# Patch attention, a linear recurrent scan and a routed expert feed-forward network

A Trainium2 kernel in raw Bass, and a series of changes to it. Each change is traced through the code, then its result is given.

The kernel first runs 32 units of two images each through patch attention: the tensor engine forms queries, keys, values and projections in PSUM (`ring` and `qp`), the vector engine makes the key and value products, gpsimd sums pixels and weighs scores, and the scalar engine takes means, squares and copies. Input units rotate through four slots of `x`, loaded by the sync engine. The projected tokens then pass through a recurrent scan and through 16 iterations of a four-expert network whose routes and expert biases are held as a rounded high part plus a residue in `route`, `exact` and `b3_low`. Those late buffers reuse SBUF bytes freed when the allocation block of `prodv` and `rows` closed. Each engine runs its own instruction stream, and counted semaphores alone order the engines.

## The inputs

The reference program's inputs, by name, type and shape:

~~~text
x: float32 [64, 64, 64, 64]
L0_tok_ln_q_w: float32 [64]
L0_tok_ln_q_b: float32 [64]
L0_tok_Wq: float32 [64, 64]
L0_tok_ln_kv_w: float32 [64]
L0_tok_ln_kv_b: float32 [64]
L0_tok_Wkv: float32 [128, 64]
L0_tok_proj_w: float32 [64, 64]
L0_tok_proj_b: float32 [64]
L0_attn_a: float32 [64]
L0_attn_W_B: float32 [64, 64]
L0_attn_b_B: float32 [64]
L0_attn_W_C: float32 [64, 64]
L0_attn_b_C: float32 [64]
L0_attn_W_D: float32 [64, 64]
L0_attn_b_D: float32 [64]
L0_ffn_sW1: float32 [64, 64]
L0_ffn_sb1: float32 [64]
L0_ffn_sW2: float32 [64, 128]
L0_ffn_sb2: float32 [128]
L0_ffn_sW3: float32 [128, 64]
L0_ffn_sb3: float32 [64]
L0_ffn_eW1: float32 [4, 64, 128]
L0_ffn_eb1: float32 [4, 128]
L0_ffn_eW2: float32 [4, 128, 64]
L0_ffn_eb2: float32 [4, 64]
L0_ffn_eW3: float32 [4, 64, 64]
L0_ffn_eb3: float32 [4, 64]
L0_ffn_gW: float32 [64, 4]
L0_ffn_gb: float32 [4]
~~~

## The kernel

This version passes the check below. Parts that the changes do not touch are left out, as marked.

~~~python
from contextlib import ExitStack
import numpy as np
import concourse.bass as bass
from concourse import mybir
ALU = mybir.AluOpType
ACT = mybir.ActivationFunctionType
AX = mybir.AxisListType
F32 = mybir.dt.float32
F32R = mybir.dt.float32r
P = 128
B, C, H, W = 64, 64, 64, 64
S = 4
N_PIX = S * S
HEADS = 8
D = C // HEADS
HW = (H // S) * (W // S)
PAIRS = B // 2
UNITS = PAIRS
PX = H * W
PT = HW // 2
CH = 512
NC = PX // 2 // CH
G32 = HW // 8
E = 4
NF = 4
DT = 1.0 / HW
L = 16
NCK = HW // L
EPS = 1e-5
ITERS = PAIRS // 2
G = 2 * HW // P
K_ONES, K_CEN, K_EYE, K_IND, K_AVG, K_UP, K_EPS, K_SEL, K_END = 0, 128, 256, 384, 448, 512, 528, 529, 1041
V_LNQW, V_LNQB, V_LNKW, V_LNKB, V_PROJB, V_A, V_BB, V_BC, V_BD, N_VEC = range(10)
T_RAW, T_PROJ, T_VEC, T_END = 0, 384, 512, 512 + N_VEC
R_SSM, R_EW1, R_SW1, R_B3, R_SW2, R_GW, R_SW3, R_EW2, R_EW3, R_GB, R_EB, R_CC, R_END = (
    0, 384, 896, 1088, 1216, 1344, 1376, 1440, 1696, 1824, 1828, 1837, 1901)
H_B3, H_SEL, H_ONES, H_END = 0, P, 5 * P, 6 * P
LOW = 32
N_ROUTE = LOW + 2 * E
SV_A, SV_S, SV_NM, SV_F, SV_FB, SV_CD, SV_NS, SV_G, N_SV = range(9)
N_COEFS = 17 + 4 * 4
HP = PAIRS * HW // 2
HS = HP // L
N_PIECE = HP // CH
Q = HS // 2
N_BLOCK, STEPS = 4, L // 4
STORE = 16
VALUE_ORDER = (0, 2, 1, 3)
N_PRE = 4
N_SUM = N_PIX - N_PRE
N_RES = 4
# ... lines 52 to 73 left out
def build(nc, t):
    ctx = ExitStack()
    with ctx:
        def sb(name, *shape):
            return ctx.enter_context(nc.sbuf_tensor("sb_" + name, list(shape), F32))
        def sem(name):
            return ctx.enter_context(nc.semaphore(name))
        ring = [ctx.enter_context(nc.psum_tensor(f"ring{i}", [P, 2, CH], F32)) for i in range(2)]
        qp = ctx.enter_context(nc.psum_tensor("qp", [P, 2, CH], F32))
        bank_sq = ctx.enter_context(nc.psum_tensor("bank_sq", [P, CH], F32))
        bank_ms = ctx.enter_context(nc.psum_tensor("bank_ms", [P, CH], F32))
# ... lines 85 to 109 left out
        sv = sb("sv", P, N_SV)
        cz = sb("cz", P, L + 1, 2)
        cv = sb("cv", P, L + 1, 2)
        cacc = sb("cacc", P, 2, L // 2, 2)
        far = sb("far", P, 2, 3, 2)
        with (nc.sbuf_tensor("sb_prodv", [P, 2, N_PIX, PT], F32) as prodv,
              nc.sbuf_tensor("sb_rows", [P, 2 * NC, N_PIX // 2, G32], F32) as rows):
            pass
        exact = ctx.enter_context(nc.sbuf_tensor("sb_exact", [P, H_END], F32R))
        b3_low = ctx.enter_context(nc.sbuf_tensor("sb_b3_low", [P, P], F32R))
        route = ctx.enter_context(nc.sbuf_tensor("sb_route", [P, CH], F32R))
        parts_q = ctx.enter_context(nc.sbuf_tensor("sb_parts_q", [P, 2, CH], F32R))
        raw = tok_w[:, T_RAW:T_PROJ]
        projw = tok_w[:, T_PROJ:T_VEC]
        vecs = tok_w[:, T_VEC:T_END]
        wssm = rest_w[:, R_SSM:R_EW1].rearrange("p (a n) -> p a n", a=3)
        ew1 = rest_w[:, R_EW1:R_SW1].rearrange("p (e n) -> p e n", e=E)
        sw1 = rest_w[:, R_SW1:R_SW1 + P]
        b3 = rest_w[:, R_B3:R_SW2]
        sw2 = rest_w[:, R_SW2:R_GW]
        gw = rest_w[:, R_GW:R_SW3]
# ... lines 131 to 136 left out
        def vec(n):
            return vecs[:, n:n + 1]
# ... lines 139 to 143 left out
        def ind(b):
            return const[:, K_IND + 32 * b:K_IND + 32 * b + 32]
        def avg(b):
            return const[:, K_AVG + 32 * b:K_AVG + 32 * b + 32]
# ... lines 148 to 238 left out
        taken = [sem(f"taken{r}") for r in range(6)]
        sum_mm = sem("sum_mm")
        sum_taken = sem("sum_taken")
        weights_rounded = sem("weights_rounded")
        weights_split = sem("weights_split")
        squares_high = sem("squares_high")
        squares_split = sem("squares_split")
        routing_high = sem("routing_high")
        routing_low = sem("routing_low")
        route_cleared = sem("route_cleared")
        out_rows_mm = sem("out_rows_mm")
        out_squared = sem("out_squared")
        out_square_sum = sem("out_square_sum")
        out_log_ready = sem("out_log_ready")
        out_rstd_ready = sem("out_rstd_ready")
        out_ready = sem("out_ready")
        stored = [sem(f"stored{i}") for i in range(2)]
        def count(value):
            return max(value, 0) if isinstance(value, int) else value
        def pipeline(eng, step, total):
            lead, tail = NF, NF
            for n in range(lead):
                step(n, n % NF)
            with eng.Fori(1, (total - tail) // NF) as k:
                for m in range(NF):
                    step(k * NF + m, m)
            for n in range(total - tail, total):
                step(n, n % NF)
# ... lines 267 to 305 left out
        vin = xsq[:, 3 * CH:4 * CH]
        def at(j):
            return slice(j * HS, (j + 1) * HS)
        def piece(n, size=CH):
            return slice(n * size, (n + 1) * size)
# ... lines 311 to 318 left out
        def tokens_of(g):
            return slice((g % 2) * HS + (g // 2) * P, (g % 2) * HS + (g // 2 + 1) * P)
# ... lines 321 to 323 left out
        RING, SIDE = 4, 2
# ... lines 325 to 350 left out
        def wait_made(eng, *use):
            eng.wait_ge(ring_mm, order[use] + 1)
        def wait_taken(eng, *use):
            bank, earlier = place[use]
            eng.wait_ge(taken[bank], earlier + 1)
# ... lines 356 to 374 left out
        def relu_expert2(eng, i, n):
            if i >= 1:
                wait_taken(eng, "spread", i - 1, n)
            relu(eng, h2e[:, n % 2, n // 2], ebias[:, 4 + n // 2:5 + n // 2], "expert2", i, n)
        def x_count(u, m):
            return (u - m) * 8 + (16 if m == 0 else 32)
        def first_patch_sums(eng, b):
# ... lines 382 to 384 left out
            done = [first_sums] * 4 if b == 0 else [sum8_ready, sum4_ready, sum2_ready, patch_summed]
            eng.wait_ge(*((x_first_half, 16) if b == 0 else (x_in[0], 16)))
            eng.tensor_tensor(own[:, :, :], pix[:, :, 0:8], pix[:, :, 8:16], ALU.add).then_inc(done[0], 1)
            eng.wait_ge(done[0], 1)
            eng.tensor_tensor(own[:, :, 0:4], own[:, :, 0:4], own[:, :, 4:8], ALU.add).then_inc(done[1], 1)
            eng.wait_ge(done[1], 2 if b == 0 else 1)
            eng.tensor_tensor(own[:, :, 0:2], own[:, :, 0:2], own[:, :, 2:4], ALU.add).then_inc(done[2], 1)
            eng.wait_ge(done[2], 3 if b == 0 else 1)
            eng.tensor_tensor(sum16[:, b * PT:(b + 1) * PT].rearrange("p (a i) -> p a i", i=G32), own[:, :, 0], own[:, :, 1],
                              ALU.add).then_inc(done[3], 1)
# ... lines 395 to 399 left out
        def patch_sums_rest(eng, u):
# ... lines 401 to 406 left out
            eng.tensor_tensor(sum16[:, :].rearrange("p (a i) -> p a i", i=G32), rows[:, :, 0], rows[:, :, 1],
                              ALU.add).then_inc(patch_summed, 1)
        def by_group(a):
            return a.rearrange("p (a f k) -> p a f k", a=2, f=2)
        def in_order(a):
            return a.rearrange("p (f a k) -> p a f k", a=2, f=2)
        block = ctx.enter_context(nc.Block())
        @block.sync
        def _(sp):
            def load(u):
                m = u % NF
                for b in range(2):
                    sp.dma_start(x[:, m, b].rearrange("p c n -> p (c n)"),
                                 t["x"][u][:, b * (PX // 2):(b + 1) * (PX // 2)]
                                 ).then_inc(x_first_half if isinstance(u, int) and u == 0 and b == 0 else x_in[m], 16)
            def load_chunks(u, first):
                m = u % NF
                sp.wait_ge(values_mm, (u - NF) * NC + 2 * (first + 1))
                sp.dma_start(x[:, m, :, first::2, :], t["x"][u].rearrange("p (b c n) -> p b c n", b=2, c=NC)[:, :, first::2, :]
                             ).then_inc(x_in[m], 16)
            def spread_weights(u):
                sp.wait_ge(weights_ready, u + 1)
                for k in range(0, NC, 2):
                    sp.wait_ge(values_weighted, count(NC * (u - 1) + k + 2))
                    for i in range(2):
                        for c in VALUE_ORDER[k:k + 2]:
                            sp.dma_start(wbc[:, c, i, :],
                                         wgt[32 * c + i:32 * c + 32:2, None, :].to_broadcast([16, D, CH])
                                         ).then_inc(weights_spread[c], 16)
            sp.dma_start(tok_w[:, :], t["tok_w"]).then_inc(tok_in, 16)
            sp.dma_start(const[:, 0:K_SEL], t["const"][:, 0:K_SEL]).then_inc(const_in, 16)
            load(0)
            for u in range(1, NF):
                load(u)
            sp.dma_start(rest_w[:, :], t["rest_w"]).then_inc(rest_in, 16)
            sp.dma_start(const[:, K_SEL:K_END], t["const"][:, K_SEL:K_END]).then_inc(select_in, 16)
            spread_weights(0)
            for n in range(UNITS):
                if n + NF < UNITS:
                    load_chunks(n + NF, 0)
                if n + 1 < UNITS:
                    spread_weights(n + 1)
                if n + NF < UNITS:
                    load_chunks(n + NF, 1)
            def store(i, p):
                sp.wait_ge(out_ready, i + 1)
                sp.dma_start(t["out"][i], out_t[:, p].rearrange("p a n -> p (a n)")).then_inc(stored[p], 16)
            with sp.Fori(0, ITERS // 2) as k:
                for p in range(2):
                    store(2 * k + p, p)
            for p in range(2):
                sp.wait_ge(stored[p], STORE * (ITERS // 2))
        @block.gpsimd
        def _(pool):
# ... lines 461 to 464 left out
            def shift_scores(u):
                pool.wait_ge(score_max_ready, u + 1)
                pool.tensor_tensor(scores_of(score), scores_of(score), by_patch(smx), ALU.subtract).then_inc(scores_shifted, 1)
            def weigh_scores(u):
                pool.wait_ge(scores_exp, u + 1)
                for c in range(NC):
                    pool.wait_ge(weights_spread[c], 32 * u)
                pool.tensor_tensor(wgt[:, :], score[:, :], rstd[:, :], ALU.mult).then_inc(weights_raw, 1)
            def norm_scores(u):
                pool.wait_ge(weights_raw, u + 1)
                pool.wait_ge(inverse_sum_ready, u + 1)
                pool.tensor_tensor(scores_of(wgt), scores_of(wgt), by_patch(srz), ALU.mult).then_inc(weights_ready, 1)
            def add_pixels(u, k):
                c = VALUE_ORDER[k]
                pool.wait_ge(values_weighted, NC * u + k + 1)
                part = prodv[:, :, :, G32 * c:G32 * (c + 1)]
                pool.tensor_tensor(part[:, :, N_SUM - N_PRE:N_SUM], part[:, :, N_SUM - N_PRE:N_SUM], part[:, :, N_SUM:N_PIX],
                                   ALU.add).then_inc(pixels_added, 1)
# ... lines 483 to 487 left out
            def step(n, m):
                nxt = not isinstance(n, int) or n + 1 < UNITS
                nxt2 = not isinstance(n, int) or n + 2 < UNITS
                if nxt2:
                    patch_sums_first(pool, n + 2, (m + 2) % NF)
                    patch_sums_rest(pool, n + 2)
                if nxt:
                    shift_scores(n + 1)
                add_pixels(n, 0)
                if nxt:
                    weigh_scores(n + 1)
                add_pixels(n, 1)
                if nxt:
                    norm_scores(n + 1)
                add_pixels(n, 2)
                add_pixels(n, 3)
            pipeline(pool, step, UNITS)
            pool.wait_ge(rest_in, 16)
            pool.wait_ge(projected_mm, UNITS)
            pool.tensor_copy(exact[:, H_B3:H_SEL], b3).then_inc(weights_rounded, 1)
            pool.wait_ge(select_in, 16)
            pool.tensor_copy(exact[:, H_SEL:H_ONES], const[:, K_SEL:K_END]).then_inc(weights_rounded, 1)
            pool.tensor_copy(exact[:, H_ONES:H_END], const[:, K_ONES:K_CEN]).then_inc(weights_rounded, 1)
            pool.memset(route[:, :].bitcast(F32), 0.0).then_inc(route_cleared, 1)
            pool.wait_ge(weights_rounded, 3)
            pool.tensor_tensor(b3_low[:, :], b3, exact[:, H_B3:H_SEL].bitcast(F32), ALU.subtract).then_inc(weights_split, 1)
            def split_squares(i):
                if i > 1:
                    pool.wait_ge(gates_shifted, i)
                pool.wait_ge(centred_squared, i + 1)
                pool.wait_ge(norm_variance_mm, i)
                pool.tensor_tensor(parts_q[:, 0, :], sq3, one.to_broadcast([P, CH]), ALU.mult).then_inc(squares_high, 1)
                pool.wait_ge(squares_high, i)
                pool.tensor_tensor(parts_q[:, 1, :], sq3, parts_q[:, 0, :].bitcast(F32), ALU.subtract).then_inc(squares_split, 1)
            for i in range(1, ITERS):
                split_squares(i)
        @block.scalar
        def _(act):
            act.preload_act_table_set("natural_log_exp_and_others")
            def take_means(u, m):
                act.wait_ge(patch_summed, u + 1)
                if isinstance(u, int) and u == 0:
                    act.wait_ge(first_sums, 4)
                act.activation(means[:, m, 0, :], sum16[:, :], ACT.Copy, scale=1.0 / N_PIX).then_inc(mean_taken, 1)
                act.activation(means[:, m, 1, :], sum16[:, :], ACT.Square, scale=1.0 / N_PIX).then_inc(mean_taken, 1)
            def q_square(u):
# ... lines 534 to 542 left out
            def query(u, m):
                act.wait_ge(q_scaled, u + 1)
                act.wait_ge(keys_times_q, count(NC * u - NC))
                act.activation(qbuf[:, m % 2], qraw[:, :, :], ACT.Identity,
                               scale=float(C) ** -0.5, bias=bqkv[:, 0:1]).then_inc(q_ready, 1)
            def squares(u, m, b):
                if isinstance(u, int) and u == 0:
                    act.wait_ge(*((x_first_half, 16) if b == 0 else (x_in[0], 16)))
                elif b == 0:
                    act.wait_ge(x_in[m], x_count(u, m))
# ... lines 553 to 568 left out
            act.wait_ge(setup_mm, 1)
            act.activation(wqkv[:, :, :].rearrange("p a n -> p (a n)"), banks[0][:, 0:3 * P], ACT.Copy).then_inc(weights_centred, 1)
            squares(0, 0, 0)
            squares(0, 0, 1)
# ... lines 573 to 588 left out
            def scale_out():
# ... lines 590 to 592 left out
                for o, dst in enumerate((out_z, out_v)):
                    for j in range(L):
                        act.activation(dst[:, j], out_mat, ACT.Copy, scale=cz[:, j + 1, o:o + 1]).then_inc(scaled_out, 1)
            def forcing(h):
                act.wait_ge(coefs, N_COEFS)
# ... lines 598 to 625 left out
            def norm_sq(i):
                act.wait_ge(centred_mm, i + 1)
                act.wait_ge(norm_variance_mm, i)
                act.wait_ge(squares_split, count(i - 1))
                act.activation(sq3, bank_cen[:, :], ACT.Square).then_inc(centred_squared, 1)
# ... lines 631 to 647 left out
            def norm_rstd(i):
                act.wait_ge(norm_variance_mm, i + 1)
                act.wait_ge(normed_ready, i)
                act.activation(ln3, bank_var[:, :], ACT.Ln, bias=eps).then_inc(norm_log_ready, 1)
                act.wait_ge(norm_log_ready, i + 1)
                act.activation(ln3, ln3, ACT.Exp, scale=-0.5).then_inc(norm_rstd_ready, 1)
            def out_sq(i):
                act.wait_ge(out_rows_mm, i + 1)
                act.wait_ge(out_square_sum, i)
                act.activation(ysq, bank_base[:, :], ACT.Square).then_inc(out_squared, 1)
            def out_rstd(i):
                act.wait_ge(out_square_sum, i + 1)
# ... lines 660 to 663 left out
            def copy_logits(i):
                act.wait_ge(logits_mm, i + 1)
                act.wait_ge(logits_turned, i)
                act.activation(lg_rows, bank_var[:, 0:P], ACT.Copy).then_inc(logits_copied, 1)
            def exp_logits(i):
                act.wait_ge(logits_shifted, i + 1)
                act.activation(lgx, lgx, ACT.Exp).then_inc(logits_exp, 1)
            def exp_gates(i):
                act.wait_ge(gates_shifted, i + 1)
                act.activation(pick, pick, ACT.Exp).then_inc(gates_exp, 1)
            norm_rstd(0)
            act.preload_act_table(ACT.Silu)
            act.wait_ge(gelu_ready, 2 * N_PIECE)
            silu(1, 0)
            copy_logits(0)
            relu_shared1(act, 0)
            silu(1, 1)
            relu_expert1(act, 0, 0, 0)
            norm_sq(1)
            silu(1, 2)
# ... lines 684 to 690 left out
            for i in range(ITERS + 2):
                live, ahead, behind = i < ITERS, i + 1 < ITERS, i >= 2
                if i > 0:
                    if live:
                        copy_logits(i)
                        relu_shared1(act, i)
                    if ahead:
                        norm_sq(i + 1)
                    if live:
                        exp_logits(i)
                    if behind:
                        out_sq(i - 2)
                    if live:
                        relu_expert1(act, i, 0, 0)
                        relu_expert1(act, i, 1, 0)
                        exp_gates(i)
                        relu_expert1(act, i, 2, 0)
                        relu_expert1(act, i, 3, 0)
                        relu_shared2(act, i, 0)
                    if ahead:
                        norm_rstd(i + 1)
                if live:
                    for n in range(2):
                        relu_expert2(act, i, n)
                if behind:
                    out_rstd(i - 2)
                if live:
                    for n in range(2, 4):
                        relu_expert2(act, i, n)
                    act.wait_ge(routing_turned, i + 1)
                    act.activation(in_order(route[0:2 * E, :]), by_group(bank_base[0:2 * E, :]), ACT.Copy).then_inc(routing_high, 1)
        @block.tensor
        def _(pe):
            pe.wait_ge(const_in, 16)
            pe.wait_ge(weights_scaled, 3)
            pe.matmul(banks[0][:, 0:3 * P], centre, scaled[:, :],
                      start=True, stop=True).then_inc(setup_mm, 1)
            pe.matmul(banks[1][:, 0:1], raw[:, 0 * P:1 * P], vec(V_LNQB), start=True, stop=True)
            pe.matmul(banks[1][:, 1:2], raw[:, 2 * P:3 * P], vec(V_LNKB), start=True, stop=True).then_inc(setup_mm, 1)
            pe.wait_ge(biases_ready, 2)
            pe.matmul(banks[2][:, 0:1], projw[:, :], bqkv[:, 1:2], start=True, stop=True).then_inc(setup_mm, 1)
            pe.wait_ge(weights_centred, 1)
            def query(u, m):
                pe.wait_ge(mean_taken, 2 * u + 2)
                pe.wait_ge(q_scaled, u)
                pe.wait_ge(tokens_ready, count(u - 2))
                pe.wait_ge(weights_centred, 1)
                for half in range(2):
                    at = slice(half * PT, (half + 1) * PT)
                    out = slice(C * half, C * half + C)
                    for i in range(2):
                        pix = means[C * i:C * i + C, m, :, at]
                        mm = pe.matmul(qp[out, i, 0:2 * PT], image_block(ones64, i), pix, start=True, stop=True)
                for half in range(2):
                    at = slice(half * PT, (half + 1) * PT)
                    out = slice(C * half, C * half + C)
                    for i in range(2):
                        mm = pe.matmul(qp[out, i, 2 * PT:3 * PT], image_block(wqkv[:, 0, :], i),
                                       means[C * i:C * i + C, m, 0, at], start=True, stop=True)
                mm.then_inc(query_mm, 1)
# ... lines 751 to 754 left out
            def pixel_means(u, m):
                pe.wait_ge(x_in[m], x_count(u, m))
                pe.wait_ge(scores_scaled, u)
                for b in range(2):
                    mm = head_sums(bank_ms, avg(b), b, [x[:, m, b, c] for c in range(NC)])
                mm.then_inc(pixel_mean_mm, 1)
            def pixel_squares(u, m):
                pe.wait_ge(pixels_squared, 2 * u + 2)
                pe.wait_ge(variance_ready, u)
                for b in range(2):
                    mm = head_sums(bank_sq, avg(b), b, [xsq[:, (b * NC + c) * CH:(b * NC + c + 1) * CH] for c in range(NC)])
                mm.then_inc(pixel_square_mm, 1)
            def scores(u):
                pe.wait_ge(keys_times_q, NC * u + NC)
                pe.wait_ge(mean_squared, u + 1)
                for i in range(2):
                    mm = head_sums(bank_ms, ind(i), i, [prodk[:, c, i] for c in range(NC)])
                mm.then_inc(scores_mm, 1)
# ... lines 773 to 778 left out
            def keys(u, m, c):
                if c >= 2:
                    pe.wait_ge(keys_times_q, NC * u + c - 1)
                elif u <= 1:
                    pe.wait_ge(keys_times_q, count(NC * u - 1 + c))
                else:
                    pe.wait_ge(values_weighted, NC * (u - 2) + 3 + c)
                pe.wait_ge(weights_centred, 1)
                quarter(c % 2, c, wqkv[:, 1, :], m).then_inc(keys_mm, 1)
            def values(u, m, k):
                if k >= 2:
                    pe.wait_ge(values_weighted, NC * u + k - 1)
                elif u == UNITS - 1:
                    pe.wait_ge(values_weighted, NC * u - 1 + k)
                else:
                    pe.wait_ge(keys_times_q, NC * (u + 1) + 3 + k)
                pe.wait_ge(weights_centred, 1)
                quarter(k % 2, VALUE_ORDER[k], wqkv[:, 2, :], m).then_inc(values_mm, 1)
            def project(u, lo, hi):
                if lo == 0:
                    pe.wait_ge(values_weighted, NC * u + NC)
                    pe.wait_ge(tokens_ready, u)
                    pe.wait_ge(q_scaled, min(u + 3, UNITS))
                    pe.wait_ge(weights_scaled, 4)
                if hi == N_SUM:
                    pe.wait_ge(pixels_added, NC * u + NC)
                for n in range(lo, hi):
                    for i in range(2):
                        for half in range(2):
                            rows_of = slice(C * half, C * half + C)
                            mm = pe.matmul(qp[C * i:C * i + C, half, 3 * PT:4 * PT], image_block(projw, half),
                                           prodv[rows_of, i, n, :], start=(n == 0), stop=(n == N_SUM - 1))
                if hi == N_SUM:
                    mm.then_inc(projected_mm, 1)
# ... lines 813 to 835 left out
            pixel_means(1, 1)
            pixel_squares(1, 1)
            def step(n, m):
                prev, nxt, nxt2 = n >= 1, n + 1 < UNITS, n + 2 < UNITS
                m1, m2 = (m + 1) % NF, (m + 2) % NF
                if nxt:
                    keys(n + 1, m1, 0)
                    keys(n + 1, m1, 1)
                if prev:
                    project(n - 1, 0, 8)
                if nxt:
                    keys(n + 1, m1, 2)
                    keys(n + 1, m1, 3)
                if prev:
                    project(n - 1, 8, N_SUM)
                values(n, m, 0)
                if nxt:
                    scores(n + 1)
                if nxt2:
                    pixel_squares(n + 2, m2)
                values(n, m, 1)
                values(n, m, 2)
                if nxt2:
                    query(n + 2, m2)
                    values(n, m, 3)
                    pixel_means(n + 2, m2)
                elif nxt:
                    pe.wait_ge(rest_in, 16)
                    pe.wait_ge(variance_ready, UNITS)
                    pe.wait_ge(scores_scaled, UNITS)
                    drive(0, 0)
                    values(n, m, 3)
            def last_step(n, m):
                drive(0, 1)
                values(n, m, 0)
                project(n - 1, 0, N_SUM)
                values(n, m, 1)
                drive(0, 2)
                values(n, m, 2)
# ... lines 875 to 889 left out
            def local(h, b):
                pe.wait_ge(scan_step[h], min(2 * (STEPS * b + STEPS - 1), 2 * L - 3))
                for i in range(2):
                    for s in range(2):
# ... lines 894 to 919 left out
            def centre_rows(i):
                pe.wait_ge(normed_ready, i)
                pe.wait_ge(residual_ready, i * 2 * N_RES // ITERS + 1)
                pe.matmul(bank_cen[:, :], centre, tokens_in(i), start=True, stop=True).then_inc(centred_mm, 1)
            def variance_first():
                pe.wait_ge(centred_squared, 1)
                pe.matmul(bank_var[:, :], ones64, sq3, start=True, stop=True).then_inc(norm_variance_mm, 1)
            def variance_part(i, part):
                if part == 0:
                    pe.wait_ge(logits_biased, i)
                    pe.wait_ge(squares_split, i)
                    wait_taken(pe, "expert1", i - 1, SIDE, 1)
                mm = pe.matmul(bank_var[:, :], exact[:, H_ONES:H_END], parts_q[:, part, :], start=(part == 0), stop=(part == 1))
                if part == 1:
                    mm.then_inc(norm_variance_mm, 1)
# ... lines 935 to 943 left out
                pe.transpose(bank_var[:, P:2 * P], lg_rows, eye).then_inc(logits_turned, 1)
            def claim(*use):
                bank, earlier = place[use]
                pe.wait_ge(taken[bank], earlier)
                return bank_of(*use)
            def out_rows(i):
                pe.wait_ge(sum_taken, i + 1)
                pe.wait_ge(out_ready, i)
                pe.wait_ge(routing_low, min(i + 2, ITERS))
                for g in range(G):
                    mm = pe.matmul(bank_base[:, g * P:(g + 1) * P], ysum[:, tokens_of(g)], centre, start=True, stop=True)
                mm.then_inc(out_rows_mm, 1)
            def shared_first(i):
                pe.wait_ge(normed_ready, i + 1)
                pe.matmul(claim("shared1", i)[:, :], sw1, h2[:, i % 3, :], start=True, stop=True).then_inc(ring_mm, 1)
            def experts_first(i):
                for e in range(E):
                    if e == SIDE:
                        pe.wait_ge(sum_taken, count(i - 1))
                        pe.wait_ge(logits_biased, i + 1)
                    pair = [claim("expert1", i, e, m) for m in range(2)]
                    for m in range(2):
                        rows = slice(C * m, C * m + C)
                        pe.matmul(pair[m][:, :], ew1[rows, e, :], h2[rows, i % 3, :], start=True, stop=True).then_inc(ring_mm, 1)
            def shared_second(i):
                wait_taken(pe, "shared1", i)
                pair = [claim("shared2", i, m) for m in range(2)]
                for m in range(2):
                    rows = slice(C * m, C * m + C)
                    pe.matmul(pair[m][:, :], sw2[rows, :], h1s[rows, :], start=True, stop=True).then_inc(ring_mm, 1)
            def bias_part(i, part):
                if part == 0:
                    pe.wait_ge(routing_low, i + 1)
                    pe.wait_ge(sum_taken, i)
                    if i + 1 < ITERS:
                        wait_taken(pe, "expert1", i + 1, SIDE, 0)
                by = exact[0:N_ROUTE, H_B3:H_SEL] if part == 0 else b3_low[0:N_ROUTE, :]
                pe.matmul(bank_sum[:, :], by, route[0:N_ROUTE, :], start=(part == 0), stop=False, skip_group_check=True)
            def spread_routes(i):
                pe.wait_ge(routing_low, i + 1)
                for n in range(4):
                    pe.matmul(claim("spread", i, n)[:, :], exact[0:N_ROUTE, H_SEL + n * P:H_SEL + (n + 1) * P],
                              route[0:N_ROUTE, :], start=True, stop=True).then_inc(ring_mm, 1)
            def experts_second(i):
                for n in range(4):
                    im, q = n % 2, n // 2
                    bank = claim("expert2", i, n)
                    for h in range(2):
                        wait_taken(pe, "expert1", i, 2 * q + h, im)
                        mm = pe.matmul(bank[C * h:C * h + C, :], ew2[:, 2 * q + h, :], h1e[:, im, 2 * q + h],
                                       start=True, stop=True)
# ... lines 995 to 1014 left out
            pe.wait_ge(gelu_ready, 2 * N_PIECE)
            pe.wait_ge(route_cleared, 1)
            pe.wait_ge(weights_split, 1)
            variance_first()
            logits(0)
            for i in range(ITERS + 2):
# ... lines 1021 to 1024 left out
                    centre_rows(i + 1)
                if live:
                    turn_logits(i)
                if i >= 2:
                    out_rows(i - 2)
                if live:
                    experts_first(i)
                    shared_second(i)
                if late:
                    bias_part(i - 1, 0)
                    bias_part(i - 1, 1)
                    spread_routes(i - 1)
                if ahead:
                    variance_part(i + 1, 0)
                    variance_part(i + 1, 1)
                if live:
                    experts_second(i)
                if late:
                    third_layers(i - 1)
                if ahead:
# ... lines 1045 to 1048 left out
        def _(dve):
# ... lines 1050 to 1095 left out
            def query_var(u):
                dve.wait_ge(q_mean_squared, u + 1)
                dve.tensor_tensor(qstat[:, :, :], qp[:, :, PT:2 * PT], qstat[:, :, :], ALU.subtract).then_inc(q_variance_ready, 1)
            def query_scaled(u):
                dve.wait_ge(q_rstd_ready, u + 1)
                dve.wait_ge(q_ready, u)
                dve.tensor_tensor(qraw[:, :, :], qp[:, :, 2 * PT:3 * PT], qrstd[:, :, :], ALU.mult).then_inc(q_scaled, 1)
            def pixel_var(u):
                dve.wait_ge(mean_squared, u + 1)
                dve.wait_ge(pixel_square_mm, u + 1)
                dve.tensor_tensor(vstat[:, :], bank_sq[:, :], vstat[:, :], ALU.subtract).then_inc(variance_ready, 1)
            def by_pixel(a):
                return a.rearrange("p b (n i) -> p b n i", i=G32)
            def key_products(u, m, c):
                dve.wait_ge(keys_mm, NC * u + c + 1)
                if c == 0:
                    dve.wait_ge(q_ready, u + 1)
                    dve.wait_ge(scores_mm, u)
                q = qbuf[:, m % 2, :, G32 * c:G32 * (c + 1)]
                dve.tensor_tensor(by_pixel(prodk[:, c]), by_pixel(ring[c % 2][:, :, :]),
                                  q[:, :, None, :].to_broadcast([P, 2, N_PIX, G32]), ALU.mult).then_inc(keys_times_q, 1)
            def score_scale(u):
                dve.wait_ge(scores_mm, u + 1)
                dve.wait_ge(rstd_ready, u + 1)
                dve.wait_ge(weights_raw, u)
                dve.tensor_tensor(score[:, :], bank_ms[:, :], rstd[:, :], ALU.mult).then_inc(scores_scaled, 1)
            def by_patch(a):
                return a[:, :].rearrange("p (n i) -> p i n", i=G32)
            def score_max(u):
                dve.wait_ge(scores_scaled, u + 1)
                dve.tensor_reduce(smx[:, :], by_patch(score), AX.X, ALU.max).then_inc(score_max_ready, 1)
            def score_sum(u):
                dve.wait_ge(scores_exp, u + 1)
                dve.tensor_reduce(ssm[:, :], by_patch(score), AX.X, ALU.add).then_inc(exp_summed, 1)
            def score_inverse(u):
                dve.wait_ge(exp_summed, u + 1)
                dve.wait_ge(weights_ready, u)
                dve.reciprocal(srz[:, :], ssm[:, :]).then_inc(inverse_sum_ready, 1)
            def value_products(u, m, k):
                c = VALUE_ORDER[k]
                dve.wait_ge(values_mm, NC * u + k + 1)
                dve.wait_ge(weights_spread[c], 32 * (u + 1))
                if k == 0:
                    dve.wait_ge(projected_mm, u)
                dve.tensor_tensor(prodv[:, :, :, G32 * c:G32 * (c + 1)], by_pixel(ring[k % 2][:, :, :]),
                                  by_pixel(wbc[:, c]), ALU.mult).then_inc(values_weighted, 1)
            def tokens(u, m):
                dve.wait_ge(projected_mm, u + 1)
                dst = hT[:, :].rearrange("p (j u b n) -> p u b n j", j=L, b=2, n=NCK // 2)[:, u]
                dve.scalar_tensor_tensor(dst, qp[:, :, 3 * PT:4 * PT].rearrange("p b (n j) -> p b n j", j=L), bqkv[:, 2:3],
                                         means[:, m, 0, :].rearrange("p (b n j) -> p b n j", b=2, j=L),
                                         ALU.add, ALU.add).then_inc(tokens_ready, 1)
            def scan_ahead(h, j):
                if j > 1:
                    dve.wait_ge(scan_step[h], 2 * j - 2)
                if j + 1 < L:
                    dve.wait_ge(force_ready, 2 * N_BLOCK * h + 2 * ((j + 1) // STEPS) + 2)
                    dve.scalar_tensor_tensor(z[h][:, at(j + 1)], z[h][:, at(j - 1)], sv[:, SV_NS:SV_NS + 1],
                                             z[h][:, at(j + 1)], ALU.mult, ALU.add).then_inc(scan_step[h], 1)
            def scan_on(h, j):
                if j > 1:
# ... lines 1157 to 1163 left out
            def scan_last(h):
                dve.wait_ge(scan_step[h], 2 * L - 3)
                dve.tensor_tensor(seqs(vel, h), z[h][:, at(L - 1)], z[h][:, at(L - 2)],
                                  ALU.subtract).then_inc(scan_step[h], 1)
                dve.memset(start(seqs(zin, h), 0), 0.0).then_inc(carry_step[h], 1)
                dve.memset(start(seqs(vin, h), 0), 0.0).then_inc(carry_step[h], 1)
# ... lines 1170 to 1200 left out
            EARLY, BEFORE_TOKENS = 5, 9
# ... lines 1202 to 1205 left out
            pixel_var(0)
            key_products(0, 0, 2)
            key_products(0, 0, 3)
            score_scale(0)
            score_max(0)
            query_var(1)
            score_sum(0)
            score_inverse(0)
            query_scaled(1)
            def step(n, m):
                prev = not isinstance(n, int) or n >= 1
                nxt2 = not isinstance(n, int) or n + 2 < UNITS
                m1, mp = (m + 1) % NF, (m - 1) % NF
                key_products(n + 1, m1, 0)
                key_products(n + 1, m1, 1)
                pixel_var(n + 1)
                key_products(n + 1, m1, 2)
                key_products(n + 1, m1, 3)
                value_products(n, m, 0)
                if prev:
                    tokens(n - 1, mp)
                score_scale(n + 1)
                score_max(n + 1)
                value_products(n, m, 1)
                value_products(n, m, 2)
                score_sum(n + 1)
                if nxt2:
                    query_var(n + 2)
                score_inverse(n + 1)
                value_products(n, m, 3)
                if nxt2:
                    query_scaled(n + 2)
            def last_step(n, m):
# ... lines 1239 to 1285 left out
            def routing(i):
# ... lines 1287 to 1293 left out
                dve.wait_ge(logits_max, i + 1)
                dve.tensor_tensor(by_row(lgx), by_row(lg), spread(mx), ALU.subtract).then_inc(logits_shifted, 1)
            def gates(i):
                sm, rc, m1 = (l8[:, n, :] for n in range(1, 4))
# ... lines 1298 to 1303 left out
                dve.wait_ge(gates_ready, i + 1)
                dve.tensor_reduce(m1, by_row(gat), AX.X, ALU.max).then_inc(gate_max, 1)
            def gates_from_max(i):
                m1 = l8[:, 3, :]
                dve.wait_ge(gate_max, i + 1)
                dve.tensor_tensor(by_row(pick), by_row(gat), spread(m1), ALU.subtract).then_inc(gates_shifted, 1)
            def ranks(i):
                own = by_row(gat)[:, :, :, None].to_broadcast([P, 8, E, E])
# ... lines 1312 to 1319 left out
                dve.wait_ge(ties_counted, i + 1)
                dve.tensor_tensor(beat, beat, tie, ALU.subtract).then_inc(wins_ready, 1)
                dve.wait_ge(wins_ready, i + 1)
                dve.tensor_reduce(by_row(lg), bt, AX.X, ALU.add).then_inc(rank_ready, 1)
# ... lines 1324 to 1331 left out
                dve.reciprocal(inv, tot).then_inc(picked_inverse, 1)
                dve.wait_ge(picked_inverse, i + 1)
                dve.wait_ge(routing_turned, i)
                dve.tensor_tensor(by_row(wmoe), by_row(pick), spread(inv), ALU.mult).then_inc(routing_ready, 1)
            def route_low(i):
                dve.wait_ge(routing_high, i + 1)
                high = route[0:2 * E, :].bitcast(F32)
                dve.tensor_tensor(in_order(route[LOW:LOW + 2 * E, :]), by_group(bank_base[0:2 * E, :]), in_order(high),
                                  ALU.subtract).then_inc(routing_low, 1)
            def weigh(i, n):
                wait_made(dve, "spread", i, n)
                wait_taken(dve, "expert2", i, n)
                q, m = n // 2, n % 2
                dve.tensor_tensor(h2w[:, m, q], bank_of("spread", i, n)[:, :], h2e[:, m, q],
                                  ALU.mult).then_inc(taken[place["spread", i, n][0]], 1)
            def total(i):
                dve.wait_ge(sum_mm, i + 1)
                dve.wait_ge(out_rows_mm, i)
                dve.scalar_tensor_tensor(ysum, bank_sum[:, :], ebias[:, 8:9], h2[:, i % 3, :],
                                         ALU.add, ALU.add).then_inc(sum_taken, 1)
            def rows(a):
                return a.rearrange("p (n c) -> p n c", c=C)
# ... lines 1354 to 1403 left out
_OUT = (B, HW, C)
# ... lines 1405 to 1423 left out
def _rest_pack(a):
# ... lines 1425 to 1428 left out
    for i in range(2):
        r = slice(C * i, C * i + C)
        out[r, R_SW2:R_SW2 + P] = a["L0_ffn_sW2"]
        out[r, R_CC:R_END] = a["L0_attn_W_C"].T
        out[r, R_GW + E * i:R_GW + E * i + E] = a["L0_ffn_gW"]
        out[r, R_SW1 + C * i:R_SW1 + C * i + C] = a["L0_ffn_sW1"]
        out[r, R_EB + 6] = a["L0_ffn_sb1"]
        for e in range(E):
            at = R_EW1 + e * P
            out[r, at:at + P] = a["L0_ffn_eW1"][e]
        for q in range(2):
            out[r, R_EW3 + q * C:R_EW3 + (q + 1) * C] = a["L0_ffn_eW3"][2 * q + i]
            out[r, R_EB + 4 + q] = a["L0_ffn_eb2"][2 * q + i]
        for at in (0, LOW):
            out[at + E * i:at + E * i + E, R_B3 + C * i:R_B3 + C * i + C] = a["L0_ffn_eb3"]
        out[r, R_EB + 8] = a["L0_ffn_sb3"]
    for e in range(E):
        out[:, R_EW2 + e * C:R_EW2 + (e + 1) * C] = a["L0_ffn_eW2"][e]
        out[:, R_EB + e] = a["L0_ffn_eb1"][e]
    out[:, R_GB:R_EB] = a["L0_ffn_gb"]
    out[:, R_EB + 7] = a["L0_ffn_sb2"]
    return out
def kernel(**inputs):
# ... lines 1452 to 1461 left out
    t = {n: nc.dram_tensor(n, v.shape, F32, kind="ExternalInput").ap() for n, v in arrays.items()}
    t["out"] = nc.dram_tensor("out", (ITERS, P, 4 * P), F32, kind="ExternalOutput").ap()
# ... lines 1464 to 1467 left out
~~~

## The check

Each version is built for the chip and then run in the instruction-level simulator with its race detector on. The run must end, and the outputs must be finite and agree with the reference within bounds. A version can fail by a data race (a PSUM bank conflict among them), a semaphore race, a deadlock, NaN or inf, wrong values, a read of memory that it has not written, or a refusal by the build. The simulator fills memory that was never written with NaN and refuses most reads of bytes that still belong to an earlier tile.

## Change 1, to the kernel above

~~~diff
--- before.py
+++ after.py
@@ -37,6 +37,7 @@
 H_B3, H_SEL, H_ONES, H_END = 0, P, 5 * P, 6 * P
 LOW = 32
 N_ROUTE = LOW + 2 * E
+TWICE = 64
 SV_A, SV_S, SV_NM, SV_F, SV_FB, SV_CD, SV_NS, SV_G, N_SV = range(9)
 N_COEFS = 17 + 4 * 4
 HP = PAIRS * HW // 2
@@ -245,6 +246,7 @@
         squares_split = sem("squares_split")
         routing_high = sem("routing_high")
         routing_low = sem("routing_low")
+        routing_doubled = sem("routing_doubled")
         route_cleared = sem("route_cleared")
         out_rows_mm = sem("out_rows_mm")
         out_squared = sem("out_squared")
@@ -510,7 +512,9 @@
             pool.tensor_copy(exact[:, H_ONES:H_END], const[:, K_ONES:K_CEN]).then_inc(weights_rounded, 1)
             pool.memset(route[:, :].bitcast(F32), 0.0).then_inc(route_cleared, 1)
             pool.wait_ge(weights_rounded, 3)
-            pool.tensor_tensor(b3_low[:, :], b3, exact[:, H_B3:H_SEL].bitcast(F32), ALU.subtract).then_inc(weights_split, 1)
+            pool.wait_ge(route_cleared, 1)
+            low = slice(TWICE, TWICE + N_ROUTE)
+            pool.tensor_tensor(exact[low, H_B3:H_SEL], b3[low, :], exact[low, H_B3:H_SEL].bitcast(F32), ALU.subtract).then_inc(weights_split, 1)
             def split_squares(i):
                 if i > 1:
                     pool.wait_ge(gates_shifted, i)
@@ -671,6 +675,9 @@
             def exp_gates(i):
                 act.wait_ge(gates_shifted, i + 1)
                 act.activation(pick, pick, ACT.Exp).then_inc(gates_exp, 1)
+            def double_routes(i):
+                act.wait_ge(routing_high, i + 1)
+                act.activation(route[TWICE:TWICE + 2 * E, :], route[0:2 * E, :].bitcast(F32), ACT.Copy).then_inc(routing_doubled, 1)
             norm_rstd(0)
             act.preload_act_table(ACT.Silu)
             act.wait_ge(gelu_ready, 2 * N_PIECE)
@@ -698,6 +705,8 @@
                         norm_sq(i + 1)
                     if live:
                         exp_logits(i)
+                    if i <= ITERS:
+                        double_routes(i - 1)
                     if behind:
                         out_sq(i - 2)
                     if live:
@@ -950,6 +959,7 @@
                 pe.wait_ge(sum_taken, i + 1)
                 pe.wait_ge(out_ready, i)
                 pe.wait_ge(routing_low, min(i + 2, ITERS))
+                pe.wait_ge(routing_doubled, 2 * min(i + 2, ITERS))
                 for g in range(G):
                     mm = pe.matmul(bank_base[:, g * P:(g + 1) * P], ysum[:, tokens_of(g)], centre, start=True, stop=True)
                 mm.then_inc(out_rows_mm, 1)
@@ -971,14 +981,13 @@
                 for m in range(2):
                     rows = slice(C * m, C * m + C)
                     pe.matmul(pair[m][:, :], sw2[rows, :], h1s[rows, :], start=True, stop=True).then_inc(ring_mm, 1)
-            def bias_part(i, part):
-                if part == 0:
-                    pe.wait_ge(routing_low, i + 1)
-                    pe.wait_ge(sum_taken, i)
-                    if i + 1 < ITERS:
-                        wait_taken(pe, "expert1", i + 1, SIDE, 0)
-                by = exact[0:N_ROUTE, H_B3:H_SEL] if part == 0 else b3_low[0:N_ROUTE, :]
-                pe.matmul(bank_sum[:, :], by, route[0:N_ROUTE, :], start=(part == 0), stop=False, skip_group_check=True)
+            def routed_bias(i):
+                pe.wait_ge(routing_doubled, 2 * i + 2)
+                pe.wait_ge(sum_taken, i)
+                if i + 1 < ITERS:
+                    wait_taken(pe, "expert1", i + 1, SIDE, 0)
+                pe.matmul(bank_sum[:, :], exact[0:TWICE + N_ROUTE, H_B3:H_SEL], route[0:TWICE + N_ROUTE, :],
+                          start=True, stop=False, skip_group_check=True)
             def spread_routes(i):
                 pe.wait_ge(routing_low, i + 1)
                 for n in range(4):
@@ -1031,8 +1040,7 @@
                     experts_first(i)
                     shared_second(i)
                 if late:
-                    bias_part(i - 1, 0)
-                    bias_part(i - 1, 1)
+                    routed_bias(i - 1)
                     spread_routes(i - 1)
                 if ahead:
                     variance_part(i + 1, 0)
@@ -1338,6 +1346,8 @@
                 high = route[0:2 * E, :].bitcast(F32)
                 dve.tensor_tensor(in_order(route[LOW:LOW + 2 * E, :]), by_group(bank_base[0:2 * E, :]), in_order(high),
                                   ALU.subtract).then_inc(routing_low, 1)
+                dve.tensor_tensor(in_order(route[TWICE + LOW:TWICE + LOW + 2 * E, :]), by_group(bank_base[0:2 * E, :]), in_order(high),
+                                  ALU.subtract).then_inc(routing_doubled, 1)
             def weigh(i, n):
                 wait_made(dve, "spread", i, n)
                 wait_taken(dve, "expert2", i, n)
@@ -1439,7 +1449,7 @@
         for q in range(2):
             out[r, R_EW3 + q * C:R_EW3 + (q + 1) * C] = a["L0_ffn_eW3"][2 * q + i]
             out[r, R_EB + 4 + q] = a["L0_ffn_eb2"][2 * q + i]
-        for at in (0, LOW):
+        for at in (0, LOW, TWICE, TWICE + LOW):
             out[at + E * i:at + E * i + E, R_B3 + C * i:R_B3 + C * i + C] = a["L0_ffn_eb3"]
         out[r, R_EB + 8] = a["L0_ffn_sb3"]
     for e in range(E):
~~~

The change replaces the two `bias_part` matmuls by a single `routed_bias` matmul over `TWICE + N_ROUTE` partitions, with the weight residues kept in `exact` and the routes copied a second time into `route`. Two things are to be checked: whether `routing_doubled` at `2 * i + 2` always means both copies for `i` are written, and whether rows 0 to 103 of `exact` and `route` pair to the same bias sum.

`routing_doubled` gains one from `double_routes(i)` on the scalar engine and one from the second subtraction in `route_low(i)`. Every increment for i + 1 follows the scalar engine's `relu_expert2(act, i + 1, n)`, which waits for `taken` of `"spread", i, n`. `weigh(i, n)` gives that only after `spread_routes(i)`, which the tensor engine issues behind `routed_bias(i)`. While `routed_bias(i)` waits, each engine has therefore added at most i + 1, and 2i + 2 means both. The scalar copy can come in time: `double_routes(i - 1)` stands behind `exp_logits(i)`, whose logits `turn_logits(i)` gives ahead of `out_rows(i - 2)` and `routed_bias(i - 1)` in the tensor stream. The subtractions start their outputs at partitions 32 and 96; by the Trainium skill ("VectorE: DVE Perf Modes") the changed quadrant holds the second until the first finishes.

Rows 0 to 39 of `exact` pair rounded biases with the high routes (0 to 7) and the low routes (32 to 39). Gpsimd leaves the residues in rows 64 to 103; `_rest_pack` repeats the biases at 64 and 96, and `route` repeats high and low there. The rows of `route` between hold 0.0 from the `memset`. The four products are those of the two `bias_part` matmuls.

Verdict: it passes the check.

Result: the version passed the check.

## Change 2, on top of change 1

~~~diff
--- before.py
+++ after.py
@@ -675,9 +675,6 @@
             def exp_gates(i):
                 act.wait_ge(gates_shifted, i + 1)
                 act.activation(pick, pick, ACT.Exp).then_inc(gates_exp, 1)
-            def double_routes(i):
-                act.wait_ge(routing_high, i + 1)
-                act.activation(route[TWICE:TWICE + 2 * E, :], route[0:2 * E, :].bitcast(F32), ACT.Copy).then_inc(routing_doubled, 1)
             norm_rstd(0)
             act.preload_act_table(ACT.Silu)
             act.wait_ge(gelu_ready, 2 * N_PIECE)
@@ -705,8 +702,6 @@
                         norm_sq(i + 1)
                     if live:
                         exp_logits(i)
-                    if i <= ITERS:
-                        double_routes(i - 1)
                     if behind:
                         out_sq(i - 2)
                     if live:
@@ -728,6 +723,8 @@
                         relu_expert2(act, i, n)
                     act.wait_ge(routing_turned, i + 1)
                     act.activation(in_order(route[0:2 * E, :]), by_group(bank_base[0:2 * E, :]), ACT.Copy).then_inc(routing_high, 1)
+                    act.wait_ge(routing_high, i + 1)
+                    act.activation(route[TWICE:TWICE + 2 * E, :], route[0:2 * E, :].bitcast(F32), ACT.Copy).then_inc(routing_doubled, 1)
         @block.tensor
         def _(pe):
             pe.wait_ge(const_in, 16)
~~~

The change removes `double_routes` and issues its copy into `route[TWICE:TWICE + 2 * E, :]` at the end of the scalar iteration, right after the `routing_high` copy. Two things are to be checked: whether the matmuls of the previous iteration have finished reading `route` before that copy writes it, and whether `routing_doubled` still counts one scalar and one vector increment for each `i` when `routed_bias` and `out_rows` wait.

In scalar iteration i the new copy follows `relu_expert2(act, i, n)` for n = 0 to 3. From i = 1 each of these waits for `taken` of `"spread", i - 1, n`, which `weigh(i - 1, n)` increments after `wait_made(dve, "spread", i, n)` for its own i. All four matmuls of `spread_routes(i - 1)` are then complete, and `routed_bias(i - 1)` was issued ahead of them; by the Trainium skill ("TensorE: Matmul & The Clock Gate") matmuls complete in program order. For i = 0 the earlier writer is the `memset`: `norm_rstd(0)` waits for `norm_variance_mm` 1, which `variance_first()` gives behind `pe.wait_ge(route_cleared, 1)`.

The copy stands under `if live:`, one increment for each of 16 iterations, and `route_low(i)` adds one per i. Both increments for i + 1 stand behind the `taken` waits on `spread_routes(i)`, which follows `routed_bias(i)`. So 2i + 2 there is i + 1 from each engine. `out_rows(i)` asks for step i + 1, ahead of `spread_routes(i + 1)`, with a ceiling of 2 * 16 = 32.

Verdict: it passes the check.

Result: the version passed the check.

## Change 3, on top of change 2

~~~diff
--- before.py
+++ after.py
@@ -117,7 +117,6 @@
               nc.sbuf_tensor("sb_rows", [P, 2 * NC, N_PIX // 2, G32], F32) as rows):
             pass
         exact = ctx.enter_context(nc.sbuf_tensor("sb_exact", [P, H_END], F32R))
-        b3_low = ctx.enter_context(nc.sbuf_tensor("sb_b3_low", [P, P], F32R))
         route = ctx.enter_context(nc.sbuf_tensor("sb_route", [P, CH], F32R))
         parts_q = ctx.enter_context(nc.sbuf_tensor("sb_parts_q", [P, 2, CH], F32R))
         raw = tok_w[:, T_RAW:T_PROJ]
@@ -1343,8 +1342,6 @@
                 high = route[0:2 * E, :].bitcast(F32)
                 dve.tensor_tensor(in_order(route[LOW:LOW + 2 * E, :]), by_group(bank_base[0:2 * E, :]), in_order(high),
                                   ALU.subtract).then_inc(routing_low, 1)
-                dve.tensor_tensor(in_order(route[TWICE + LOW:TWICE + LOW + 2 * E, :]), by_group(bank_base[0:2 * E, :]), in_order(high),
-                                  ALU.subtract).then_inc(routing_doubled, 1)
             def weigh(i, n):
                 wait_made(dve, "spread", i, n)
                 wait_taken(dve, "expert2", i, n)
@@ -1446,7 +1443,7 @@
         for q in range(2):
             out[r, R_EW3 + q * C:R_EW3 + (q + 1) * C] = a["L0_ffn_eW3"][2 * q + i]
             out[r, R_EB + 4 + q] = a["L0_ffn_eb2"][2 * q + i]
-        for at in (0, LOW, TWICE, TWICE + LOW):
+        for at in (0, LOW):
             out[at + E * i:at + E * i + E, R_B3 + C * i:R_B3 + C * i + C] = a["L0_ffn_eb3"]
         out[r, R_EB + 8] = a["L0_ffn_sb3"]
     for e in range(E):
~~~

The change deletes `b3_low`, the vector subtraction into `route[TWICE + LOW:TWICE + LOW + 2 * E, :]`, and the packing of the expert biases at `TWICE` and `TWICE + LOW`. Two things are to be checked: whether `routing_doubled` reaches the counts that `routed_bias` and `out_rows` wait for, and whether rows 64 to 103 of `exact` hold the bias residues that `routed_bias` is to add.

`routed_bias(i)` waits for `routing_doubled` 2i + 2, and the increment left for each i is the scalar copy at the end of iteration i. After scalar iteration 0 the count is 1. Tensor iteration 1 reaches `routed_bias(0)`, which waits for 2. The second count belongs to the scalar copy of iteration 1, and ahead of it there stands `norm_rstd(2)`, which waits for `norm_variance_mm` 3. `variance_first()` and `variance_part(1, 1)` have made 2. The third is `variance_part(2, 1)`, which the tensor engine issues after `routed_bias(0)`. The scalar engine waits for the tensor engine and the tensor engine for the scalar engine.

`_rest_pack` now places the expert biases at rows 0 and 32 only, so the subtraction over rows 64 to 103 no longer sees them and forms none of their residues. Rows 96 to 103 of `route` also lose the low routes. The sum would lack its residue terms. This second fault is met later, because the matmul that reads those rows stands behind the wait that never ends.

Verdict: it deadlocks.

Result: the version deadlocked.

~~~text
DeadlockException: Deadlock detected!
simulate(): machine quiescent with 5 timeline(s) still parked — deadlock:
  Core 0: ACT waits for PE, PE waits for ACT.
  The program has branches, so an instruction said to be still to come may never run.
  Core 0: ACT is stuck at I-1647 (EventSemaphore, just before kernel.py:654): norm_variance_mm (Sem168) is 2 and must be >= 3. PE I-7600 (Matmult, kernel.py:937) would add 1, but comes 9 instructions after I-7585, where PE is stuck; 13 more instructions would add to it.
  Core 0: PE is stuck at I-7585 (EventSemaphore, just before kernel.py:985): routing_doubled (Sem210) is 1 and must be >= 2. ACT I-1666 (Activation, kernel.py:726) would add 1, but comes 12 instructions after I-1647, where ACT is stuck; 14 more instructions would add to it.
[cut]
~~~
